# A change to a kernel

A Trainium2 kernel in raw Bass. Each change is traced through the code before it is run; then its result is given, and at the end why.

## The inputs

The reference program's inputs, by name, type and shape:

~~~text
r_strength: float32 [512, 4, 4]
r_x: float32 [512, 256]
L0_rec_er_W1: float32 [256, 256]
L0_rec_er_b1: float32 [256]
L0_rec_er_g1: float32 [256]
L0_rec_er_be1: float32 [256]
L0_rec_er_W2: float32 [2048, 256]
L0_rec_er_b2: float32 [2048]
L0_rec_ei_W1: float32 [256, 256]
L0_rec_ei_b1: float32 [256]
L0_rec_ei_g1: float32 [256]
L0_rec_ei_be1: float32 [256]
L0_rec_ei_W2: float32 [2048, 256]
L0_rec_ei_b2: float32 [2048]
L0_rec_Wq_r: float32 [512, 512]
L0_rec_bq_r: float32 [512]
L0_rec_Wq_i: float32 [512, 512]
L0_rec_bq_i: float32 [512]
L0_rec_Wk_r: float32 [512, 512]
L0_rec_bk_r: float32 [512]
L0_rec_Wk_i: float32 [512, 512]
L0_rec_bk_i: float32 [512]
L0_rec_Wv_r: float32 [512, 512]
L0_rec_bv_r: float32 [512]
L0_rec_Wv_i: float32 [512, 512]
L0_rec_bv_i: float32 [512]
L0_rec_Wo_r: float32 [512, 512]
L0_rec_bo_r: float32 [512]
L0_rec_Wo_i: float32 [512, 512]
L0_rec_bo_i: float32 [512]
L0_rec_int_Wr: float32 [4, 512, 512]
L0_rec_int_Wi: float32 [4, 512, 512]
L0_rec_meas_Mr: float32 [512, 512]
L0_rec_meas_Mi: float32 [512, 512]
L0_rec_post_W: float32 [512, 512]
L0_rec_post_b: float32 [512]
L0_rec_post_g: float32 [512]
L0_rec_post_be: float32 [512]
~~~

## The kernel

This version passes the check below. Parts that the changes do not touch are left out, as marked.

~~~python
from contextlib import ExitStack
import concourse.bass as bass
from concourse import mybir
ALU = mybir.AluOpType
ACT = mybir.ActivationFunctionType
AX = mybir.AxisListType
F32 = mybir.dt.float32
BF16 = mybir.dt.bfloat16
P = 128
B, IN, HID, D, N, OUT, H = 512, 256, 256, 512, 4, 512, 8
HALVES = 2
HB = B // HALVES
BT = B // P
KH = HID // P
KD = D // P
C = H // 2
G = HB // 32
BANKS = 8
SLOTS = 3
SLOT = 2048
DW = 3
AHEAD = 2
TINY = 1e-37
EPS = 1e-5
SCALE = (D // H) ** -0.5
def timeline():
    steps = [("enc",), ("encT",)]
    for h in range(HALVES):
# ... lines 29 to 45 left out
        for et in range(KD):
            steps += [("inter", h, et, 0)]
            if et:
                steps += [("cosines", h, et - 1)]
            steps += [("inter", h, et, 1)]
            if et:
                steps += [("super", h, et - 1)]
    return steps + [("cosines", 1, KD - 1), ("meas", 0), ("super", 1, KD - 1), ("amp", 0), ("square", 1), ("meas", 1),
                    ("norm", 1), ("amp", 1), ("rnorm", 1), ("post", 0), ("post", 1)]
def tiles_of(step):
# ... lines 56 to 68 left out
        for np_ in range(2):
# ... lines 70 to 72 left out
    if s == "score":
        return [(("score", *a, g), "sq_ready", 1) for g in range(G)]
    if s == "value":
        return [(("value", *a, 0), "vr_ready", 1), (("value", *a, 1), "vi_ready", 1)]
    if s == "mix":
        return [(("mix", *a, c), "mix_by_dve" if c % 2 else "mix_by_act", 4) for c in range(C)]
    if s == "attn_out":
        return [(("attn_out", *a, et, ri), "ai_ready" if ri else "ar_ready", 1) for et in range(KD) for ri in range(2)]
    if s == "inter":
        return [(("inter", *a, 0), "rr_ready", 1), (("inter", *a, 1), "ri_ready", 2), (("inter", *a, 2), "ri_ready", 1)]
    if s == "norm":
        return [(("norm", *a), "norm_read", 1)]
    if s == "meas":
        out = []
        for op in range(2):
            out += [(("meas", *a, op, 0), "mrr_ready", 1), (("meas", *a, op, 1), "m_ready", 2), (("meas", *a, op, 2), "m_ready", 1)]
        return out
    if s == "post":
        return [(("post", *a, bt), "post_sum", 1) for bt in range(HB // P)]
    return []
def loads_of(step):
    s, a = step[0], step[1:]
    if s == "nodes":
        return [("W2", 0, a[1]), ("W2", 1, a[1])]
    if s == "qk":
        return [("Wqk", a[1])]
    if s == "value" and a[1] == 0:
        return [("Wv", 0), ("Wv", 1)]
    if s == "attn_out" and a[1] == 0:
        return [("Wo", 0), ("Wo", 1)]
    if s == "inter":
        return [("Wint", a[1], a[2])]
    if s == "meas" and a[0] == 0:
        return [("M", 0), ("M", 1)]
    if s == "post" and a[0] == 0:
        return [("Wp",)]
    return []
def build(nc, out, xT, w1, w2r, w2i, wqk, wvr, wvi, wor, woi, wint, mr, mi, wp, cols, rows, ident, mask, strength):
# ... lines 111 to 114 left out
        for key, sem, k in tiles_of(st):
# ... lines 116 to 140 left out
    with ExitStack() as ctx:
        def sb(name, shape, dt=F32):
            return ctx.enter_context(nc.sbuf_tensor(name, shape, dt))
        ps = [ctx.enter_context(nc.psum_tensor(f"bank{i}", [P, 512], F32)) for i in range(BANKS)]
        sems = {}
        def sem(name):
            if name not in sems:
                sems[name] = ctx.enter_context(nc.semaphore(name))
            return sems[name]
        ring = sb("ring", [P, SLOTS, SLOT])
        dw = sb("dw", [P, DW, 1024])
        X = sb("X", [P, 12288])
        Y = sb("Y", [P, 8192])
        T = sb("T", [P, 72 * 256])
        hT = sb("hT", [P, 2, KH, B])
        sq = sb("sq", [P, 2, 512])
# ... lines 157 to 162 left out
        small = sb("small", [P, 40])
        rnorm = sb("rnorm", [P, 2 * HALVES])
        ssum0 = sb("ssum0", [P, KD, HB])
        Q = X[:, 0:8192].rearrange("p (u h v q) -> p u h v q", u=2, h=2, v=2)
        K = X[:, 8192:12288].rearrange("p (u h q) -> p u h q", u=2, h=2)
        A = X[:].rearrange("p (r k n b) -> p r k n b", r=3, k=KD, n=N)
        S = Y[:].rearrange("p (e k q) -> p e k q", e=2, k=KD)
        S_node = Y[:].rearrange("p (e k g n b) -> p e k n g b", e=2, k=KD, g=G, n=N)
        MX = Y[:].rearrange("p (r c q) -> p r c q", r=2, c=C)
        def A_rows(r, k, rh):
            return A[:, r, k, :, rh * P:(rh + 1) * P].rearrange("p n (g b) -> p n g b", g=4)
        def t(kb, size):
            return T[:, kb * 256:kb * 256 + size]
        V = t(0, 8192).rearrange("p (g c f) -> p g c f", g=G, c=C)
        PR = t(32, 4096).rearrange("p (u q b) -> p u q b", u=4, q=32)
        sm = [t(48 + j, 256) for j in range(8)]
        st_bc = t(0, 4096).rearrange("p (s b) -> p s b", s=16)
        yq = [Y[:, j * 2048:(j + 1) * 2048] for j in range(4)]
        RI2 = [[z.rearrange("p (r n b) -> p r n b", r=2, n=N) for z in half]
               for half in ((yq[0], yq[1], yq[2], t(16, 2048)), (yq[0], yq[1], t(16, 2048), yq[0]))]
        zsq2 = [[z.rearrange("p (r q) -> p r q", r=2) for z in half]
                for half in ((yq[3], yq[3], yq[3], t(24, 2048)), (yq[2],) * KD)]
        n2 = t(32, 1024)
        y0 = t(36, 1024)
        y2 = t(40, 1024)
        pr = t(24, 3072).rearrange("p (r k b) -> p r k b", r=2, k=6)
        cc = t(36, 1536).rearrange("p (k b) -> p k b", k=6)
        PL = t(24, 1536).rearrange("p (k b) -> p k b", k=6)
        PU = t(30, 1536).rearrange("p (k b) -> p k b", k=6)
        prod = t(44, 2048).rearrange("p (r n b) -> p r n b", r=2, n=N)
        U = t(44, 2048).rearrange("p (r n b) -> p r n b", r=2, n=N)
        Efl = T[:, 52 * 256:54 * 256].bitcast(BF16).rearrange("p (n b) -> p n b", n=N)
        Eij = T[:, 56 * 256:59 * 256].bitcast(BF16).rearrange("p (k b) -> p k b", k=6)
        Wt = t(59, 1024).rearrange("p (n b) -> p n b", n=N)
        SUP2 = [z.rearrange("p (r k b) -> p r k b", r=2, k=KD) for z in (t(64, 2048), yq[3])]
        xs = t(0, 1024).rearrange("p (k b) -> p k b", k=2)
        w1s = t(4, 1024).rearrange("p (e k o) -> p e k o", e=2, k=2)
        b1s = t(8, 512)
        hs = t(10, 2048).rearrange("p (u f) -> p u f", u=BT)
        hn = t(18, 2048).rearrange("p (u f) -> p u f", u=BT)
        stat = t(26, 48).rearrange("p (u e s) -> p u e s", u=BT, e=2)
        aggr = t(27, 16).rearrange("p (u e s) -> p u e s", u=BT, e=2)
        ev = [t(28 + j, 8).rearrange("p (u e) -> p u e", u=BT) for j in range(4)]
# ... lines 206 to 221 left out
        def bias(name, j, lo=0, hi=P):
            return col[lo:hi, bcol[name] + j:bcol[name] + j + 1]
        def slot(st, ld):
            return ring[:, load_at[(st, ld)] % SLOTS, :]
        def unit(*key):
            return dw[:, unit_at[key] % DW, :]
        def bank(key):
            return ps[number[key] % BANKS][:, :]
        def full(eng, key):
            eng.wait_ge(sem("tile_full"), number[key] + 1)
        def read_of(eng, key):
            s, n = emptied[number[key]]
            eng.wait_ge(sem(s), n)
        NV, NA, NP, NR = 21, 4, 8, 3
        sup_index = lambda h, et: h * KD + et
        def superposed(eng, tiles):
            eng.wait_ge(sem("sup_v"), NV * tiles)
            eng.wait_ge(sem("sup_p"), NP * tiles)
            eng.wait_ge(sem("sup_r"), NR * tiles)
        def weighted_sum(eng, h, et, r, name, before):
            z = prod[:, r]
            eng.tensor_tensor(z, RI2[h][et][:, r], Wt[:], ALU.mult).then_inc(sem(name), 1)
            eng.wait_ge(sem(name), before + 1)
            eng.tensor_tensor(z[:, 0:2], z[:, 0:2], z[:, 2:4], ALU.add).then_inc(sem(name), 1)
            eng.wait_ge(sem(name), before + 2)
            eng.tensor_tensor(SUP2[h][:, r, et], z[:, 0], z[:, 1], ALU.add).then_inc(sem(name), 1)
        def ssum(eng, h, et):
            ks = slice(0, KD) if et is None else slice(et, et + 1)
            s2 = ssum2[h]
            if h:
                full(eng, ("inter", h, KD - 1, 1, 2))
                superposed(eng, sup_index(h, et) + 1)
            eng.tensor_tensor(s2[:, ks], SUP2[h][:, 0, ks], SUP2[h][:, 1, ks], ALU.add).then_inc(sem("ssum_ready"), 1)
        block = ctx.enter_context(nc.Block())
        @block.sync
        def _(sp):
# ... lines 258 to 261 left out
            sp.dma_start(msk[:], mask).then_inc(sem("in_const"), 16)
            src = {"W2": lambda e, np_: (w2r, w2i)[e][:, np_, :], "Wqk": lambda c: wqk[:, c, :],
                   "Wv": lambda r: (wvr, wvi)[r], "Wo": lambda r: (wor, woi)[r],
                   "Wint": lambda et, np_: wint[:, et, np_, :], "M": lambda r: (mr, mi)[r], "Wp": lambda: wp}
            for n, (st, ld) in enumerate(loads):
                if n >= SLOTS:
                    sp.wait_ge(sem("tile_full"), last_tile[last_use[n - SLOTS]] + 1)
                    if last_use[n - SLOTS][0] == "inter":
                        sp.wait_ge(sem("dw_ready"), max(v for k, v in unit_at.items() if k[0] == last_use[n - SLOTS]) + 1)
                sp.dma_start(ring[:, n % SLOTS, :], src[ld[0]](*ld[1:])).then_inc(sem(f"slot{n % SLOTS}"), 16)
# ... lines 272 to 274 left out
            def begin(key):
                n = number[key]
                if n >= BANKS:
                    s, k = emptied[n - BANKS]
                    pe.wait_ge(sem(s), k)
            def norm(h):
                key = ("norm", h)
                begin(key)
                pe.wait_ge(sem("supsq_ready"), h + 1)
                for bt in range(2):
                    for k in range(KD):
                        mm = pe.matmul(bank(key)[:, 2 * bt:2 * bt + 2], ssq1[:, k, bt * P:(bt + 1) * P], ones[:, 0:2],
                                       start=k == 0, stop=k == KD - 1)
                mm.then_inc(sem("tile_full"), 1)
# ... lines 289 to 301 left out
                    mm.then_inc(sem("tile_full"), 1)
            def weights(st, ld):
                n = load_at[(st, ld)]
                if n not in seen:
                    seen.add(n)
                    pe.wait_ge(sem(f"slot{n % SLOTS}"), 16 * (n // SLOTS + 1))
                return slot(st, ld)
# ... lines 309 to 319 left out
                        mm.then_inc(sem("tile_full"), 1)
# ... lines 321 to 328 left out
                        mm.then_inc(sem("tile_full"), 1)
# ... lines 330 to 343 left out
                                mm.then_inc(sem("tile_full"), 1)
# ... lines 345 to 357 left out
                            mm.then_inc(sem("tile_full"), 1)
# ... lines 359 to 368 left out
                        mm.then_inc(sem("tile_full"), 1)
# ... lines 370 to 378 left out
                        mm.then_inc(sem("tile_full"), 1)
# ... lines 380 to 394 left out
                        mm.then_inc(sem("tile_full"), 1)
# ... lines 396 to 408 left out
                            mm.then_inc(sem("tile_full"), 1)
# ... lines 410 to 427 left out
                        mm.then_inc(sem("tile_full"), 1)
# ... lines 429 to 458 left out
                        mm.then_inc(sem("tile_full"), 1)
        @block.scalar
        def _(act):
            act.dma_start(xs[:], xT).then_inc(sem("in_x"), 16)
            act.wait_ge(sem("in_const"), 48)
            for st in steps:
# ... lines 465 to 477 left out
                if s == "nodes":
                    h, np_ = a
                    if h and np_ == 0:
                        superposed(act, sup_index(h - 1, KD - 2) + 1)
                    for n in (2 * np_, 2 * np_ + 1):
                        for dp in range(2):
                            key = ("nodes", h, 0, n, dp)
                            full(act, key)
                            for d in range(2):
                                act.activation(S_node[:, 0, 2 * dp + d, n], bank(key)[:, d * HB:(d + 1) * HB].rearrange("p (g b) -> p g b", g=G), ACT.Identity,
                                               bias=bias("b2r", 4 * n + 2 * dp + d)).then_inc(sem("sr_ready"), 1)
                if s == "qk":
                    h, c = a
                    if h == 0 and c == 0:
                        act.wait_ge(sem("ncol_ready"), 1)
                    for np_ in range(2):
                        nn = slice(np_ * 512, (np_ + 1) * 512)
                        key = ("qk", h, c, np_, "kr")
                        full(act, key)
                        src = bank(key)
                        u = c % 2
                        act.activation(K[0:64, u, 0, nn], src[0:64], ACT.Identity, bias=bias("bkr", c, 0, 64)).then_inc(sem("qk_by_act"), 1)
                        act.activation(K[64:128, u, 1, nn], src[64:128], ACT.Identity, bias=bias("bkr", c, 64, 128)).then_inc(sem("qk_by_act"), 1)
                        key = ("qk", h, c, np_, "qr")
                        full(act, key)
                        src = bank(key)
                        act.activation(Q[0:64, u, 0, 0, nn], src[0:64], ACT.Identity, bias=bias("bqr", c, 0, 64)).then_inc(sem("qk_by_act"), 1)
                        act.activation(Q[64:128, u, 0, 1, nn], src[0:64], ACT.Identity, bias=ncol[0:64, c:c + 1], scale=-1.0).then_inc(sem("qk_by_act"), 1)
                        act.activation(Q[64:128, u, 1, 0, nn], src[64:128], ACT.Identity, bias=bias("bqr", c, 64, 128)).then_inc(sem("qk_by_act"), 1)
                        act.activation(Q[0:64, u, 1, 1, nn], src[64:128], ACT.Identity, bias=ncol[64:128, c:c + 1], scale=-1.0).then_inc(sem("qk_by_act"), 1)
                if s == "score":
                    h, c = a
                    if h and c == 0:
                        act.wait_ge(sem("ri_ready"), 6 * KD * h)
                    for g in range(G):
                        i = (h * C + c) * G + g
                        full(act, ("score", h, c, g))
                        if i >= 2:
                            act.wait_ge(sem("diag_ready"), i - 1)
                        act.activation(sq[:, i % 2, :], bank(("score", h, c, g)), ACT.Square).then_inc(sem("sq_ready"), 1)
                if s == "value":
                    h, g = a
                    if g == 0 and h:
                        superposed(act, KD * h)
                        act.wait_ge(sem("supsq_ready"), h)
                        read_of(act, ("norm", h - 1))
                    key = ("value", h, g, 0)
                    full(act, key)
                    dst = V[:, g].rearrange("p c (u f) -> p c u f", u=4)[:, :, 0:4:3, :]
                    act.activation(dst, bank(key).rearrange("p (c u f) -> p c u f", c=C, u=2), ACT.Copy).then_inc(sem("vr_ready"), 1)
                if s == "softmax":
                    (h,) = a
# ... lines 530 to 533 left out
                if s == "mix":
                    h, gp = a
                    for c in range(0, C, 2):
                        key = ("mix", h, gp, c)
                        full(act, key)
                        for x, lo, r in ((0, 0, 0), (0, 64, 1), (1, 0, 1), (1, 64, 0)):
                            src = bank(key)[lo:lo + 64, x * 256:(x + 1) * 256]
                            dst = MX[lo:lo + 64, r, c, gp * 256:(gp + 1) * 256]
                            act.activation(dst, src, ACT.Identity, bias=bias("bvi" if r else "bvr", c, lo, lo + 64)).then_inc(sem("mix_by_act"), 1)
                if s == "attn_out":
                    h, np_ = a
                    for et in range(KD):
                        key = ("attn_out", h, np_, et, 0)
                        full(act, key)
                        act.activation(A_rows(0, et, np_), bank(key).rearrange("p (g n b) -> p n g b", g=4, n=N),
                                       ACT.Identity, bias=bias("bor", et)).then_inc(sem("ar_ready"), 1)
                if s == "inter":
                    h, et, np_ = a
                    key = ("inter", h, et, np_, 0)
                    full(act, key)
                    i = 2 * sup_index(h, et) + np_
                    if i >= 2:
                        act.wait_ge(sem("ri_ready"), 3 * i - 3)
                    if et == 0:
                        act.wait_ge(sem("diag_ready"), (h + 1) * C * G)
                    act.activation(sq[:, i % 2, :], bank(key), ACT.Copy).then_inc(sem("rr_ready"), 1)
                if s == "cosines":
                    h, et = a
                    q = sup_index(h, et)
                    RI = RI2[h][et]
                    act.wait_ge(sem("ri_ready"), 6 * q + 6)
                    if q:
                        if (h, et) == (0, KD - 1):
                            act.wait_ge(sem("sup_v"), NV * q)
                        else:
                            act.wait_ge(sem("sup_v"), NV * (q - 1) + 1)
                    act.activation(zsq2[h][et], RI.rearrange("p r n b -> p r (n b)"), ACT.Square).then_inc(sem("sup_a"), 1)
                    act.wait_ge(sem("sup_v"), NV * q + 1)
                    act.activation(y0, n2, ACT.Abs_reciprocal_sqrt).then_inc(sem("sup_a"), 1)
                    act.wait_ge(sem("sup_a"), NA * q + 2)
                    act.activation(y2, y0, ACT.Square).then_inc(sem("sup_a"), 1)
                    act.wait_ge(sem("in_s"), 16 * h + 16)
                    if q:
                        superposed(act, q)
                    act.activation(Wt[:], st_bc[:, 0:16:5, :], ACT.Copy).then_inc(sem("sup_a"), 1)
                if s == "square":
                    (h,) = a
                    superposed(act, KD * (h + 1))
                    act.activation(ssq[:], SUP2[h].rearrange("p r k b -> p r (k b)"), ACT.Square).then_inc(sem("norm_a"), 1)
                if s == "rnorm":
                    (h,) = a
                    act.wait_ge(sem("norm_v"), 4 * h + 1)
                    act.activation(small[:, 12:14], small[:, 10:12], ACT.Abs_reciprocal_sqrt).then_inc(sem("norm_a"), 1)
                if s == "meas":
                    (h,) = a
                    for op in range(2):
                        key = ("meas", h, op, 0)
                        full(act, key)
                        if h == 0:
                            act.wait_ge(sem("ri_ready"), 6 * KD * HALVES)
                        else:
                            act.wait_ge(sem("m_ready"), 3 * op + 3)
                        act.activation(sq[:, op, :], bank(key), ACT.Copy).then_inc(sem("mrr_ready"), 1)
                if s == "amp":
                    (h,) = a
                    act.wait_ge(sem("m_ready"), 6 * h + 6)
                    if h:
                        act.wait_ge(sem("amp_v"), 1)
                    act.activation(msq[:], MRI2[h].rearrange("p r o b -> p r (o b)"), ACT.Square).then_inc(sem("amp_a"), 1)
# ... lines 603 to 618 left out
        def _(dve):
            done = {}
            def mark(ins, name):
                done[name] = done.get(name, 0) + 1
                ins.then_inc(sem(name), 1)
                return done[name]
            def step(ins, name):
                dve.wait_ge(sem(name), mark(ins, name))
            def refine(y, x, y_, name, tmp):
                step(dve.tensor_tensor(tmp, y_, y_, ALU.mult), name)
                step(dve.scalar_tensor_tensor(tmp, tmp, -0.5, x, ALU.mult, ALU.mult), name)
                return dve.scalar_tensor_tensor(y, tmp, 1.5, y_, ALU.add, ALU.mult)
            def rnorms(h):
                full(dve, ("norm", h))
                dve.tensor_copy(small[:, 34:36], bank(("norm", h))[:, 0:4:2]).then_inc(sem("norm_read"), 1)
                dve.wait_ge(sem("norm_read"), h + 1)
                step(dve.tensor_scalar(small[:, 10:12], small[:, 34:36], 1e-8, None, ALU.add), "norm_v")
                dve.wait_ge(sem("norm_a"), 2 * h + 2)
                step(refine(rnorm[:, 2 * h:2 * h + 2], small[:, 10:12], small[:, 12:14], "norm_v", small[:, 34:36]), "norm_v")
            def complex_parts(dst, u, key, name, before):
                halves = lambda z: z.rearrange("p (n b) -> p n b", n=2)
                rr = halves(sq[:, u, :])
                full(dve, (*key, 1))
                dve.tensor_tensor(dst[:, 0], rr, halves(bank((*key, 1))), ALU.subtract).then_inc(sem(name), 1)
                dve.tensor_tensor(dst[:, 1], rr, halves(bank((*key, 1))), ALU.add).then_inc(sem(name), 1)
                full(dve, (*key, 2))
                dve.wait_ge(sem(name), before + 2)
                dve.tensor_tensor(dst[:, 1], halves(bank((*key, 2))), dst[:, 1], ALU.subtract).then_inc(sem(name), 1)
            dve.memset(ones[:], 1.0).then_inc(sem("ones_ready"), 1)
            dve.wait_ge(sem("in_b1"), 16)
            dve.wait_ge(sem("in_const"), 48)
            dve.tensor_scalar(ncol[:], col[:, bcol["bqr"]:bcol["bqr"] + 4], -1.0, None, ALU.mult).then_inc(sem("ncol_ready"), 1)
            for st in steps:
                s, a = st[0], st[1:]
# ... lines 653 to 684 left out
                if s == "qk":
                    h, c = a
                    u = c % 2
                    for np_ in range(2):
# ... lines 689 to 698 left out
                        for dst, (x, bb) in ((Q[0:64, u, 1, 0, nn], lo), (Q[64:128, u, 1, 1, nn], lo),
                                             (Q[64:128, u, 0, 0, nn], hi), (Q[0:64, u, 0, 1, nn], hi)):
                            dve.tensor_scalar(dst, x, bb, None, ALU.add).then_inc(sem("qk_by_dve"), 1)
                if s == "score":
                    h, c = a
                    for g in range(G):
# ... lines 705 to 708 left out
                        dve.tensor_reduce(diag[:, g, c * 8:(c + 1) * 8], sq[:, i % 2, :].rearrange("p (x v n b) -> p x v n b", x=2, v=2, n=N)[:, :, 0],
                                          AX.X, ALU.add).then_inc(sem("diag_ready"), 1)
                if s == "value":
                    h, g = a
# ... lines 713 to 718 left out
                    src = bank(key).rearrange("p (c u f) -> p c u f", c=C, u=2)
                    dve.tensor_copy(dst, src).then_inc(sem("vi_ready"), 1)
                if s == "softmax":
                    (h,) = a
                    X0 = sm[6].rearrange("p (g m q) -> p g m q", g=2, m=4)
                    dve.wait_ge(sem("diag_ready"), (h + 1) * C * G)
                    for m in range(4):
                        for gq in range(4):
# ... lines 727 to 752 left out
                if s == "mix":
                    h, gp = a
                    def spread(g):
                        wk = sm[6].rearrange("p (g q) -> p g q", g=G)
                        if g >= 4:
                            full(dve, ("mix", h, g // 2 - 2, C - 1))
                        dve.tensor_tensor(PR[:, g % 4], wk[:, g].unsqueeze(2).to_broadcast([P, 32, 32]),
                                          msk[:].unsqueeze(1).to_broadcast([P, 32, 32]), ALU.mult).then_inc(sem("prob_by_dve"), 1)
                    if gp == 0:
                        spread(1)
                        spread(3)
                    for c in range(1, C, 2):
                        key = ("mix", h, gp, c)
                        full(dve, key)
                        for x, lo, r in ((0, 0, 0), (0, 64, 1), (1, 0, 1), (1, 64, 0)):
                            src = bank(key)[lo:lo + 64, x * 256:(x + 1) * 256]
                            dst = MX[lo:lo + 64, r, c, gp * 256:(gp + 1) * 256]
                            dve.tensor_scalar(dst, src, bias("bvi" if r else "bvr", c, lo, lo + 64), None, ALU.add).then_inc(sem("mix_by_dve"), 1)
                    if 2 * gp + 5 < G:
                        spread(2 * gp + 5)
                if s == "attn_out":
                    h, np_ = a
                    for et in range(KD):
                        key = ("attn_out", h, np_, et, 1)
                        full(dve, key)
                        dve.tensor_scalar(A_rows(1, et, np_), bank(key).rearrange("p (g n b) -> p n g b", g=4, n=N),
                                          bias("boi", et), None, ALU.add).then_inc(sem("ai_ready"), 1)
                if s == "inter":
                    h, et, np_ = a
                    i = 2 * sup_index(h, et) + np_
                    dve.wait_ge(sem("rr_ready"), i + 1)
                    if np_ == 0 and sup_index(h, et) >= 3:
                        superposed(dve, sup_index(h, et) - 2)
                    complex_parts(RI2[h][et][:, :, 2 * np_:2 * np_ + 2, :], i % 2, ("inter", h, et, np_), "ri_ready", 3 * i)
                if s == "cosines":
                    h, et = a
                    q = sup_index(h, et)
                    RI = RI2[h][et]
                    dve.wait_ge(sem("sup_a"), NA * q + 1)
                    dve.wait_ge(sem("ri_ready"), 6 * q + 6)
                    zsq = zsq2[h][et]
                    mark(dve.scalar_tensor_tensor(n2, zsq[:, 0], TINY, zsq[:, 1], ALU.max, ALU.add), "sup_v")
                    dve.wait_ge(sem("sup_v"), done["sup_v"])
                    step(dve.tensor_scalar(Efl[:], n2.rearrange("p (n b) -> p n b", n=N), TINY, None, ALU.is_le), "sup_v")
                    o = 0
                    for k in (1, 2, 3):
                        mark(dve.tensor_tensor(Eij[:, o:o + 4 - k, :], Efl[:, 0:4 - k, :], Efl[:, k:4, :], ALU.add), "sup_v")
                        o += 4 - k
                    dve.wait_ge(sem("sup_v"), NV * q + 5)
                    dve.wait_ge(sem("sup_a"), NA * q + 3)
                    step(dve.scalar_tensor_tensor(y2, y2, -0.5, n2, ALU.mult, ALU.mult), "sup_v")
                    step(dve.scalar_tensor_tensor(y0, y2, 1.5, y0, ALU.add, ALU.mult), "sup_v")
                    if q:
                        superposed(dve, q)
                    step(dve.tensor_tensor(U[:].rearrange("p r n b -> p r (n b)"), RI[:].rearrange("p r n b -> p r (n b)"),
                                           y0.unsqueeze(1).to_broadcast([P, 2, 1024]), ALU.mult), "sup_v")
                    mark(dve.tensor_tensor(pr[:, :, 0:3, :], U[:, :, 0:3, :], U[:, :, 1:4, :], ALU.mult), "sup_v")
                    mark(dve.tensor_tensor(pr[:, 0, 3:5, :], U[:, 0, 0:2, :], U[:, 0, 2:4, :], ALU.mult), "sup_v")
                    dve.wait_ge(sem("sup_v"), done["sup_v"])
                    dve.wait_ge(sem("sup_p"), NP * q + 2)
                    step(dve.tensor_tensor(cc[:], pr[:, 0], Eij[:], ALU.add), "sup_v")
                    step(dve.tensor_tensor(cc[:], cc[:], pr[:, 1], ALU.add), "sup_v")
                if s == "super":
                    h, et = a
                    q = sup_index(h, et)
                    RI = RI2[h][et]
                    o = 0
                    for k in (1, 2, 3):
                        low = st_bc[:, 4 * k:4 * k + 5 * (3 - k) + 1:5, :]
                        mark(dve.tensor_tensor(PL[:, o:o + 4 - k, :], cc[:, o:o + 4 - k, :], low, ALU.mult), "sup_v")
                        o += 4 - k
                    dve.wait_ge(sem("sup_v"), done["sup_v"])
                    dve.wait_ge(sem("sup_a"), NA * q + 4)
                    o = 0
                    for k in (1, 2, 3):
                        step(dve.tensor_tensor(Wt[:, 0:4 - k, :], Wt[:, 0:4 - k, :], PL[:, o:o + 4 - k, :], ALU.add), "sup_v")
                        o += 4 - k
                    dve.wait_ge(sem("sup_p"), NP * q + 5)
                    o = 0
                    for k in (1, 2, 3):
                        step(dve.tensor_tensor(Wt[:, k:4, :], Wt[:, k:4, :], PU[:, o:o + 4 - k, :], ALU.add), "sup_v")
                        o += 4 - k
                    assert done["sup_v"] == NV * (q + 1), done["sup_v"]
                    if et == KD - 1:
                        weighted_sum(dve, h, et, 0, "sup_r", NR * q)
                        if h:
                            ssum(dve, h, et)
                if s == "square":
                    (h,) = a
                    if h == 0:
                        superposed(dve, KD)
                        ssum(dve, h, None)
                    dve.wait_ge(sem("norm_a"), 2 * h + 1)
# ... lines 846 to 848 left out
                if s == "meas":
                    (h,) = a
                    for op in range(2):
                        dve.wait_ge(sem("mrr_ready"), 2 * h + op + 1)
                        complex_parts(MRI2[h][:, :, 2 * op:2 * op + 2, :], op, ("meas", h, op), "m_ready", 6 * h + 3 * op)
                if s == "amp":
                    (h,) = a
                    dve.wait_ge(sem("amp_a"), 3 * h + 1)
                    step(dve.scalar_tensor_tensor(m2, msq[:, 0], TINY, msq[:, 1], ALU.max, ALU.add), "amp_v")
                    dve.wait_ge(sem("amp_a"), 3 * h + 3)
                    step(dve.scalar_tensor_tensor(my2, my2, -0.5, m2, ALU.mult, ALU.mult), "amp_v")
                    step(dve.scalar_tensor_tensor(my, my2, 1.5, my, ALU.add, ALU.mult), "amp_v")
                    dve.tensor_tensor(amp2[h], m2, my, ALU.mult).then_inc(sem("amp_ready"), 1)
                    dve.wait_ge(sem("amp_ready"), h + 1)
                if s == "post":
                    (h,) = a
                    dve.wait_ge(sem("in_post"), 16)
                    for bt in range(2):
                        i = 2 * h + bt
                        key = ("post", h, bt)
                        full(dve, key)
                        dve.scalar_tensor_tensor(pos[:, i, :], bank(key), rnorm[:, i:i + 1], prow[:, 0], ALU.mult, ALU.add).then_inc(sem("post_sum"), 1)
                        dve.wait_ge(sem("post_sum"), i + 1)
                        step(dve.bn_stats(small[:, 28:34], pos[:, i, :]), "post_s")
# ... lines 873 to 883 left out
        def _(pool):
            pool.wait_ge(sem("in_const"), 48)
            derived = [0]
            def derive(n):
                st, j, _ = units[n]
                if n >= DW:
                    pool.wait_ge(sem("tile_full"), units[n - DW][2] + 1)
                part = []
                for ld in loads_of(st):
                    k = load_at[(st, ld)]
                    pool.wait_ge(sem(f"slot{k % SLOTS}"), 16 * (k // SLOTS + 1))
                    w = ring[:, k % SLOTS, :]
                    if st[0] == "inter":
# ... lines 897 to 900 left out
                d = dw[:, n % DW, :].rearrange("p (a f) -> p a f", a=part[0].shape[1])
                pool.tensor_tensor(d, part[0], part[1], ALU.add).then_inc(sem("dw_ready"), 1)
            def derive_upto(n):
                while derived[0] <= n:
                    derive(derived[0])
                    derived[0] += 1
            for at_, st in enumerate(steps):
                s, a = st[0], st[1:]
                if s == "score":
                    h, c = a
                    for g in range(G):
                        i = (h * C + c) * G + g
                        v = sq[:, i % 2, :].rearrange("p (x v q) -> p x v q", x=2, v=2)
                        pool.wait_ge(sem("sq_ready"), i + 1)
                        pool.tensor_tensor(v[:, :, 0], v[:, :, 0], v[:, :, 1], ALU.add).then_inc(sem("masked"), 1)
                        pool.wait_ge(sem("masked"), 2 * i + 1)
                        m = v[:, :, 0].rearrange("p x (n b) -> p x n b", n=N)
                        pool.tensor_tensor(m, m, msk[:].unsqueeze(1).unsqueeze(1).to_broadcast([P, 2, N, 32]), ALU.mult).then_inc(sem("masked"), 1)
                if s == "mix":
                    h, gp = a
                    def spread(g):
                        wk = sm[6].rearrange("p (g q) -> p g q", g=G)
                        if g >= 4:
                            full(pool, ("mix", h, g // 2 - 2, C - 1))
                        pool.wait_ge(sem("smx_out"), 16 * (h + 1))
                        pool.tensor_tensor(PR[:, g % 4], wk[:, g].unsqueeze(2).to_broadcast([P, 32, 32]),
                                           msk[:].unsqueeze(1).to_broadcast([P, 32, 32]), ALU.mult).then_inc(sem("prob_by_pool"), 1)
                    if gp == 0:
                        spread(0)
# ... lines 930 to 932 left out
                    if gp == G // 2 - 1:
                        full(pool, ("mix", h, G // 2 - 1, C - 1))
                        pool.dma_start(st_bc[:], strength[0:1, :, h * HB:(h + 1) * HB].to_broadcast([P, 16, HB])).then_inc(sem("in_s"), 16)
                if s == "attn_out":
                    h, np_ = a
                    for et in range(KD):
                        i = (h * 2 + np_) * KD + et + 1
                        pool.wait_ge(sem("ar_ready"), i)
                        pool.wait_ge(sem("ai_ready"), i)
                        bb = slice(np_ * P, (np_ + 1) * P)
                        pool.tensor_tensor(A[:, 2, et, :, bb], A[:, 0, et, :, bb], A[:, 1, et, :, bb], ALU.add).then_inc(sem("asum_ready"), 1)
                    if np_ == 0:
                        derive_upto(unit_at[(("inter", h, 0, 0), 0)])
                if s == "inter":
                    h, et, np_ = a
                    if (et, np_) == (KD - 1, 1) and h == HALVES - 1:
                        derive_upto(len(units) - 1)
                    derive_upto(min(unit_at[(st, 0)] + AHEAD, unit_at[(("inter", h, KD - 1, 1), 0)]))
                if s == "cosines":
                    h, et = a
                    q = sup_index(h, et)
                    pool.wait_ge(sem("sup_v"), NV * q + 8)
                    pool.tensor_tensor(pr[:, 1, 3:5, :], U[:, 1, 0:2, :], U[:, 1, 2:4, :], ALU.mult).then_inc(sem("sup_p"), 1)
                    pool.tensor_tensor(pr[:, :, 5, :], U[:, :, 0, :], U[:, :, 3, :], ALU.mult).then_inc(sem("sup_p"), 1)
                if s == "super":
                    h, et = a
                    q = sup_index(h, et)
                    pool.wait_ge(sem("sup_v"), NV * q + 12)
                    pool.wait_ge(sem("in_s"), 16 * h + 16)
                    o = 0
                    for k in (1, 2, 3):
                        up = st_bc[:, k:k + 5 * (3 - k) + 1:5, :]
                        pool.tensor_tensor(PU[:, o:o + 4 - k, :], cc[:, o:o + 4 - k, :], up, ALU.mult).then_inc(sem("sup_p"), 1)
                        o += 4 - k
                    pool.wait_ge(sem("sup_v"), NV * (q + 1))
                    if et < KD - 1:
                        weighted_sum(pool, h, et, 0, "sup_r", NR * q)
                    weighted_sum(pool, h, et, 1, "sup_p", NP * q + 5)
                if s == "amp" and a[0] == 0:
                    superposed(pool, HALVES * KD)
                    pool.wait_ge(sem("supsq_ready"), HALVES)
                    pool.dma_start(prow[:], rows[0:1, 512:2048].rearrange("o (j f) -> o j f", j=3).to_broadcast([P, 3, 512])).then_inc(sem("in_post"), 16)
                if s == "meas" and a[0] == 0:
                    for et in range(KD - 1):
                        ssum(pool, 1, et)
def kernel(r_strength, r_x, **w):
    import numpy as np
# ... lines 980 to 982 left out
    def tiles(m):
        k, n = m.shape
        return m.reshape(k // P, P, n).transpose(1, 0, 2)
    def turned(v):
        return v.reshape(*v.shape[:-1], -1, 2, 64)[..., ::-1, :].reshape(v.shape)
    def columns(v):
        return v.reshape(-1, P).T
    def w2(m):
        m = m.T.reshape(KH, P, 2, 2, D)
        return m.transpose(1, 2, 0, 3, 4).reshape(P, 2, -1)
    qk = np.stack([tiles(m) for m in (g["Wq_r"].T, turned(g["Wq_i"].T), g["Wk_r"].T, turned(g["Wk_i"].T))], 1)
    qk = qk.reshape(P, 4, KD, C, P).transpose(0, 3, 1, 2, 4).reshape(P, C, -1)
    vi = g["Wv_i"].T
    inter = np.stack([g["int_Wr"], g["int_Wi"]], 1)
    inter = inter.reshape(2, 2, 2, KD, P, KD, P)
    inter = inter.transpose(6, 3, 0, 1, 2, 5, 4).reshape(P, KD, 2, -1)
    cols = np.concatenate(
        [columns(g["er_b2"]), columns(g["ei_b2"]), columns(g["bq_r"]), columns(turned(g["bq_i"])), columns(g["bk_r"]),
# ... lines 1001 to 1004 left out
    arrays = {
# ... lines 1006 to 1013 left out
        "mask": np.tile(np.eye(32, dtype=np.float32), (4, 1)),
# ... lines 1015 to 1018 left out
    for name, arr in arrays.items():
        sent[f"in_{name}"] = np.ascontiguousarray(arr)
        args[name] = nc.dram_tensor(f"in_{name}", arr.shape, mybir.dt.from_np(arr.dtype), kind="ExternalInput").ap()
    out = nc.dram_tensor("out", (B, OUT), F32, kind="ExternalOutput").ap()
# ... lines 1023 to 1026 left out
~~~

## The check

Each version is built for the chip and then run in the instruction-level simulator with its race detector on. The run must end, and the outputs must be finite and agree with the reference within bounds. A version can fail by a data race, a semaphore race, a deadlock, NaN or inf, wrong values, a read of memory that it has not written, or a refusal by the build. The simulator fills memory that was never written with NaN and refuses most reads of bytes that still belong to an earlier tile.

## Change 1, to the kernel above

~~~diff
--- before.py
+++ after.py
@@ -79,7 +79,7 @@
     if s == "attn_out":
         return [(("attn_out", *a, et, ri), "ai_ready" if ri else "ar_ready", 1) for et in range(KD) for ri in range(2)]
     if s == "inter":
-        return [(("inter", *a, 0), "rr_ready", 1), (("inter", *a, 1), "ri_ready", 2), (("inter", *a, 2), "ri_ready", 1)]
+        return [(("inter", *a, 0), "rr_ready", 1), (("inter", *a, 1), "rr_ready", 1), (("inter", *a, 2), "i_ready", 1)]
     if s == "norm":
         return [(("norm", *a), "norm_read", 1)]
     if s == "meas":
@@ -187,13 +187,11 @@
         y2 = t(40, 1024)
         pr = t(24, 3072).rearrange("p (r k b) -> p r k b", r=2, k=6)
         cc = t(36, 1536).rearrange("p (k b) -> p k b", k=6)
-        PL = t(24, 1536).rearrange("p (k b) -> p k b", k=6)
-        PU = t(30, 1536).rearrange("p (k b) -> p k b", k=6)
         prod = t(44, 2048).rearrange("p (r n b) -> p r n b", r=2, n=N)
         U = t(44, 2048).rearrange("p (r n b) -> p r n b", r=2, n=N)
         Efl = T[:, 52 * 256:54 * 256].bitcast(BF16).rearrange("p (n b) -> p n b", n=N)
         Eij = T[:, 56 * 256:59 * 256].bitcast(BF16).rearrange("p (k b) -> p k b", k=6)
-        Wt = t(59, 1024).rearrange("p (n b) -> p n b", n=N)
+        Wt, W1, W2 = (t(x, 1024).rearrange("p (n b) -> p n b", n=N) for x in (59, 24, 28))
         SUP2 = [z.rearrange("p (r k b) -> p r k b", r=2, k=KD) for z in (t(64, 2048), yq[3])]
         xs = t(0, 1024).rearrange("p (k b) -> p k b", k=2)
         w1s = t(4, 1024).rearrange("p (e k o) -> p e k o", e=2, k=2)
@@ -232,12 +230,16 @@
         def read_of(eng, key):
             s, n = emptied[number[key]]
             eng.wait_ge(sem(s), n)
-        NV, NA, NP, NR = 21, 4, 8, 3
+        NV, NA, NP, NR = 17, 3, 9, 3
         sup_index = lambda h, et: h * KD + et
         def superposed(eng, tiles):
             eng.wait_ge(sem("sup_v"), NV * tiles)
             eng.wait_ge(sem("sup_p"), NP * tiles)
             eng.wait_ge(sem("sup_r"), NR * tiles)
+        def weighted(eng, dst, k, up):
+            o = (0, 3, 5)[k - 1]
+            s_ij = st_bc[:, k:k + 5 * (3 - k) + 1:5, :] if up else st_bc[:, 4 * k:4 * k + 5 * (3 - k) + 1:5, :]
+            return eng.tensor_tensor(dst[:, k:N] if up else dst[:, 0:N - k], cc[:, o:o + N - k, :], s_ij, ALU.mult)
         def weighted_sum(eng, h, et, r, name, before):
             z = prod[:, r]
             eng.tensor_tensor(z, RI2[h][et][:, r], Wt[:], ALU.mult).then_inc(sem(name), 1)
@@ -508,7 +510,7 @@
                 if s == "score":
                     h, c = a
                     if h and c == 0:
-                        act.wait_ge(sem("ri_ready"), 6 * KD * h)
+                        act.wait_ge(sem("r_ready"), 2 * KD * h)
                     for g in range(G):
                         i = (h * C + c) * G + g
                         full(act, ("score", h, c, g))
@@ -549,19 +551,26 @@
                                        ACT.Identity, bias=bias("bor", et)).then_inc(sem("ar_ready"), 1)
                 if s == "inter":
                     h, et, np_ = a
-                    key = ("inter", h, et, np_, 0)
-                    full(act, key)
                     i = 2 * sup_index(h, et) + np_
-                    if i >= 2:
-                        act.wait_ge(sem("ri_ready"), 3 * i - 3)
-                    if et == 0:
-                        act.wait_ge(sem("diag_ready"), (h + 1) * C * G)
-                    act.activation(sq[:, i % 2, :], bank(key), ACT.Copy).then_inc(sem("rr_ready"), 1)
+                    for q in range(2):
+                        full(act, ("inter", h, et, np_, q))
+                        if q == 0:
+                            if i >= 2:
+                                act.wait_ge(sem("r_ready"), i - 1)
+                            if et == 0:
+                                act.wait_ge(sem("diag_ready"), (h + 1) * C * G)
+                            dst = sq[:, i % 2, :].rearrange("p (n b) -> p n b", n=2)
+                        else:
+                            if np_ == 0 and sup_index(h, et) >= 3:
+                                superposed(act, sup_index(h, et) - 2)
+                            dst = RI2[h][et][:, 0, 2 * np_:2 * np_ + 2, :]
+                        act.activation(dst, bank(("inter", h, et, np_, q)).rearrange("p (n b) -> p n b", n=2), ACT.Copy).then_inc(sem("rr_ready"), 1)
                 if s == "cosines":
                     h, et = a
                     q = sup_index(h, et)
                     RI = RI2[h][et]
-                    act.wait_ge(sem("ri_ready"), 6 * q + 6)
+                    act.wait_ge(sem("r_ready"), 2 * q + 2)
+                    act.wait_ge(sem("i_ready"), 2 * q + 2)
                     if q:
                         if (h, et) == (0, KD - 1):
                             act.wait_ge(sem("sup_v"), NV * q)
@@ -572,10 +581,6 @@
                     act.activation(y0, n2, ACT.Abs_reciprocal_sqrt).then_inc(sem("sup_a"), 1)
                     act.wait_ge(sem("sup_a"), NA * q + 2)
                     act.activation(y2, y0, ACT.Square).then_inc(sem("sup_a"), 1)
-                    act.wait_ge(sem("in_s"), 16 * h + 16)
-                    if q:
-                        superposed(act, q)
-                    act.activation(Wt[:], st_bc[:, 0:16:5, :], ACT.Copy).then_inc(sem("sup_a"), 1)
                 if s == "square":
                     (h,) = a
                     superposed(act, KD * (h + 1))
@@ -590,7 +595,7 @@
                         key = ("meas", h, op, 0)
                         full(act, key)
                         if h == 0:
-                            act.wait_ge(sem("ri_ready"), 6 * KD * HALVES)
+                            act.wait_ge(sem("r_ready"), 2 * KD * HALVES)
                         else:
                             act.wait_ge(sem("m_ready"), 3 * op + 3)
                         act.activation(sq[:, op, :], bank(key), ACT.Copy).then_inc(sem("mrr_ready"), 1)
@@ -780,16 +785,21 @@
                 if s == "inter":
                     h, et, np_ = a
                     i = 2 * sup_index(h, et) + np_
-                    dve.wait_ge(sem("rr_ready"), i + 1)
+                    dve.wait_ge(sem("rr_ready"), 2 * i + 2)
                     if np_ == 0 and sup_index(h, et) >= 3:
                         superposed(dve, sup_index(h, et) - 2)
-                    complex_parts(RI2[h][et][:, :, 2 * np_:2 * np_ + 2, :], i % 2, ("inter", h, et, np_), "ri_ready", 3 * i)
+                    R, I = (RI2[h][et][:, r, 2 * np_:2 * np_ + 2, :] for r in range(2))
+                    dve.tensor_tensor(I, sq[:, i % 2, :].rearrange("p (n b) -> p n b", n=2), R, ALU.add).then_inc(sem("rr_ii_ready"), 1)
+                    full(dve, ("inter", h, et, np_, 2))
+                    dve.wait_ge(sem("rr_ii_ready"), i + 1)
+                    dve.tensor_tensor(I, bank(("inter", h, et, np_, 2)).rearrange("p (n b) -> p n b", n=2), I, ALU.subtract).then_inc(sem("i_ready"), 1)
                 if s == "cosines":
                     h, et = a
                     q = sup_index(h, et)
                     RI = RI2[h][et]
                     dve.wait_ge(sem("sup_a"), NA * q + 1)
-                    dve.wait_ge(sem("ri_ready"), 6 * q + 6)
+                    dve.wait_ge(sem("r_ready"), 2 * q + 2)
+                    dve.wait_ge(sem("i_ready"), 2 * q + 2)
                     zsq = zsq2[h][et]
                     mark(dve.scalar_tensor_tensor(n2, zsq[:, 0], TINY, zsq[:, 1], ALU.max, ALU.add), "sup_v")
                     dve.wait_ge(sem("sup_v"), done["sup_v"])
@@ -816,22 +826,18 @@
                     h, et = a
                     q = sup_index(h, et)
                     RI = RI2[h][et]
-                    o = 0
-                    for k in (1, 2, 3):
-                        low = st_bc[:, 4 * k:4 * k + 5 * (3 - k) + 1:5, :]
-                        mark(dve.tensor_tensor(PL[:, o:o + 4 - k, :], cc[:, o:o + 4 - k, :], low, ALU.mult), "sup_v")
-                        o += 4 - k
+                    if q:
+                        superposed(dve, q)
+                    dve.wait_ge(sem("in_s"), 16 * h + 16)
+                    mark(weighted(dve, Wt, 1, False), "sup_v")
+                    mark(weighted(dve, W1, 2, False), "sup_v")
                     dve.wait_ge(sem("sup_v"), done["sup_v"])
-                    dve.wait_ge(sem("sup_a"), NA * q + 4)
-                    o = 0
-                    for k in (1, 2, 3):
-                        step(dve.tensor_tensor(Wt[:, 0:4 - k, :], Wt[:, 0:4 - k, :], PL[:, o:o + 4 - k, :], ALU.add), "sup_v")
-                        o += 4 - k
-                    dve.wait_ge(sem("sup_p"), NP * q + 5)
-                    o = 0
-                    for k in (1, 2, 3):
-                        step(dve.tensor_tensor(Wt[:, k:4, :], Wt[:, k:4, :], PU[:, o:o + 4 - k, :], ALU.add), "sup_v")
-                        o += 4 - k
+                    dve.wait_ge(sem("sup_p"), NP * q + 3)
+                    step(dve.tensor_tensor(Wt[:], Wt[:], st_bc[:, 0:16:5, :], ALU.add), "sup_v")
+                    dve.wait_ge(sem("sup_p"), NP * q + 4)
+                    step(dve.tensor_tensor(Wt[:], Wt[:], W1[:], ALU.add), "sup_v")
+                    dve.wait_ge(sem("sup_p"), NP * q + 6)
+                    step(dve.tensor_tensor(Wt[:], Wt[:], W2[:], ALU.add), "sup_v")
                     assert done["sup_v"] == NV * (q + 1), done["sup_v"]
                     if et == KD - 1:
                         weighted_sum(dve, h, et, 0, "sup_r", NR * q)
@@ -948,6 +954,10 @@
                     if (et, np_) == (KD - 1, 1) and h == HALVES - 1:
                         derive_upto(len(units) - 1)
                     derive_upto(min(unit_at[(st, 0)] + AHEAD, unit_at[(("inter", h, KD - 1, 1), 0)]))
+                    i = 2 * sup_index(h, et) + np_
+                    R = RI2[h][et][:, 0, 2 * np_:2 * np_ + 2, :]
+                    pool.wait_ge(sem("rr_ii_ready"), i + 1)
+                    pool.tensor_tensor(R, sq[:, i % 2, :].rearrange("p (n b) -> p n b", n=2), R, ALU.subtract).then_inc(sem("r_ready"), 1)
                 if s == "cosines":
                     h, et = a
                     q = sup_index(h, et)
@@ -959,15 +969,14 @@
                     q = sup_index(h, et)
                     pool.wait_ge(sem("sup_v"), NV * q + 12)
                     pool.wait_ge(sem("in_s"), 16 * h + 16)
-                    o = 0
-                    for k in (1, 2, 3):
-                        up = st_bc[:, k:k + 5 * (3 - k) + 1:5, :]
-                        pool.tensor_tensor(PU[:, o:o + 4 - k, :], cc[:, o:o + 4 - k, :], up, ALU.mult).then_inc(sem("sup_p"), 1)
-                        o += 4 - k
+                    if q:
+                        superposed(pool, q)
+                    for dst, k, up in ((Wt, 3, True), (W1, 2, True), (W2, 1, True), (W2, 3, False)):
+                        weighted(pool, dst, k, up).then_inc(sem("sup_p"), 1)
                     pool.wait_ge(sem("sup_v"), NV * (q + 1))
                     if et < KD - 1:
                         weighted_sum(pool, h, et, 0, "sup_r", NR * q)
-                    weighted_sum(pool, h, et, 1, "sup_p", NP * q + 5)
+                    weighted_sum(pool, h, et, 1, "sup_p", NP * q + 6)
                 if s == "amp" and a[0] == 0:
                     superposed(pool, HALVES * KD)
                     pool.wait_ge(sem("supsq_ready"), HALVES)
~~~

### Trace

1. Inventory, in diff order.
 - `tiles_of`: bank releases become `rr_ready` (tiles 0, 1) and `i_ready` (tile 2).
 - `PL`, `PU` go; `W1` = T units 24..28, `W2` = 28..32, `Wt` stays 59..63.
 - Constants become NV 17, NA 3, NP 9, NR 3; helper `weighted` is new.
 - ACT: score wait on `r_ready`; inter copies tile 0 to `sq` and tile 1 to `RI2[..., 0]`; cosines loses the `Wt` copy with its `in_s` and `superposed` waits; meas waits on `r_ready`.
 - DVE: inter makes only the imaginary part; cosines waits change; super is rewritten.
 - Pool: inter adds R = sq - R; super writes four products; `before` is NP*q+6.

2. Arithmetic of inter. Before: R = rr - ii, I = tile2 - (rr + ii). Now ACT puts rr in `sq` and ii in R. DVE does `I = sq + R`, then `I = bank - I`. Pool does `R = sq - R`. The results are the same. Shapes are [P,2,256] throughout. Pool touches SBUF only, ACT and DVE read different banks, and DVE's two SBUF inputs both start at partition 0.

3. Order inside one inter trip. At i=0 ACT raises `rr_ready` to 1 and 2; DVE waits 2, raises `rr_ii_ready` to 1, and waits on that 1 before its second write to I. Pool waits 1 and then overwrites R, so DVE's read of R has completed. At i=7 the DVE wait is 16 and the pool wait 8; at i=15 they are 32 and 16. The totals match 16 trips.

4. Can ACT refill `sq` while pool or DVE still reads it? At i=2 ACT waits `r_ready` >= 1, which is pool's trip 0, itself behind DVE's read in trip 0. At i=15 it waits 14, pool's trip 13, on the same slot. For h=1 score it waits 8, trips 0 to 7. For meas 0 it waits 16, all trips. Every reader is covered.

5. Bank release: three tiles per trip. Tile 0 is free at `rr_ready` 2i+1, tile 1 at 2i+2, tile 2 at `i_ready` i+1. ACT raises `rr_ready` in that order from one FIFO queue, and the increments ride on the reading instructions. Each count names one read.

6. Does ACT's new write to R hit live data? Trips with sup_index 0, 1, 2 write yq[0..2], where `MX` lay. PE read `MX` in attn_out; the Trainium skill (TensorE page) states that matmuls complete in program order, so `tile_full` of an inter tile covers those reads. Index 3 writes units 16..24, part of `V`, read by earlier mix matmuls. Index 4 reuses yq[0] after `superposed(2)`; 5 reuses yq[1] after 3 tiles; 6 reuses 16..24 after 4, past index 3; 7 reuses yq[0] after 5, past index 4. The new ACT wait carries exactly these values.

7. Counts. DVE cosines: n2 1, Efl 2, Eij 3 to 5, y2 6, y0 7, U 8, pr 9 and 10, cc 11 and 12. Super adds two marks and three steps, giving 17. ACT: zsq, y0, y2, giving 3; DVE's `NA * q + 3` is y2. Pool: 2 + 4 + 3 = 9, and the weighted sum starts from 6. `sup_r` stays 3. At q=7 the assertion expects 136 = 17*8.

8. Coverage of the three sums. Wt: DVE k=1 low fills 0..2, pool k=3 up fills 3. W1: DVE k=2 low fills 0..1, pool k=2 up fills 2..3. W2: pool k=1 up fills 1..3, k=3 low fills 0. All six products plus the diagonal `st_bc[:, 0:16:5]` enter. Slices for k=3 are 3:4:5 and 12:13:5, one row each; offsets 0, 3, 5 match cc. DVE waits `sup_p` +3, +4, +6 before reading Wt, W1, W2, and its own two marks are waited as well. No unwritten row is read.

9. W1 and W2 lie on `pr` (24..36). Is `pr` still read? Its last read is mark 12. DVE stepped on it and pool waits NV*q+12; pool's own `pr` writes were waited by DVE at NP*q+2 before that. For the next tile DVE writes `pr` after its steps on W1 and W2, and pool behind NV*(q+1)+8. ACT's zsq for (0,3) lands on 24..32: it waits `sup_v` 51, after DVE consumed W2 of q=2. Closed.

10. Reuse of Wt across tiles: the previous weighted sums read it, in pool for real and imaginary, in DVE for real at et=3. Both new writers wait `superposed(q)`, which counts `sup_p` and `sup_r`.

11. ACT lost `superposed(act, q)`. Was y0 or y2 (36..44) relying on it against cc (36..42)? Pool reads cc in its four products. ACT writes y0 only after NV*q+1, and DVE reached that after waiting for pool's sixth increment of the previous tile. For amp 0, ACT waits `m_ready` 6; DVE reaches meas after cosines of q=7, which contains `superposed(dve, 7)`. That order is regained. The `st_bc` users now wait `in_s` 16h+16 themselves, and ACT no longer reads it there. The h=1 load follows value, whose ACT part waits for four superposed tiles.

12. Readers of RI: ACT zsq and DVE U wait `r_ready` and `i_ready` 2q+2. Pool's weighted sums come behind `sup_v` NV*(q+1), hence behind both.

13. Deadlock? Pool at trip i first derives up to unit i+2, which needs the PE tile of unit i-1. That tile needs releases of about trip i-3 from ACT and DVE, and ACT at i-1 needs pool trip i-3. All are earlier. Pool then waits DVE trip i, which needs ACT trip i, which needs pool trip i-2. At i=15 the remaining units are derived before `r_ready` 16; their M loads wait on earlier Wint uses. With two 1024-wide halves of M (inferred from the sizes) the tile waits reach only inter trips 13 and 14. Exact unit construction is partly left out (derive, timeline, measure). DVE cosines wait for pool's inter work, which precedes cosines on pool's queue.

14. No `ri_ready` consumer survives in the printed lines; unseen lines are not judged. The riskiest new access is pool's in-place R beside DVE's read of R, closed by `pool.wait_ge(sem("rr_ii_ready"), i + 1)`. No fault found; the forecast is a pass, with residual risk in left-out overlays and unit order.

Verdict before the run: it passes the check (chance of passing: 90 in 100).

### Result

The version passed the check.

## Why change 1 passed

A near version failed with a data race:

~~~text
RaceCondition: Single-core race (core 0)
READ(T) without proper synchronization with prior op WRITE(T) that updates in_s to 16, but this READ only waited on in_s >= 0. The prior op is SDMA packets on SWDGE queue 0 (qPoolDynamic) engines 0,1,2,3,4,5,6,7,8,9,10,11,12,13,14,15 (#0 on engine 0).
Prior Instruction I-4224 :  PL DMACopy wait:S[tile_full]>=120 out=[dt.float32@T_set:[[18432, 128], [256, 16], [1, 256]]] in=[dt.float32@in_strength_set:[[0, 128], [512, 16], [1, 256]]] queue=qPoolDynamic mode=Copy oob_is_err=True cce_op=AluOpType.bypass single_packet=False ant_dge_precooked=False  update:S[in_s]+=16
[cut]
~~~

From that version to this one:

~~~diff
--- before.py
+++ after.py
@@ -829,8 +829,8 @@
                     if q:
                         superposed(dve, q)
+                    dve.wait_ge(sem("in_s"), 16 * h + 16)
                     mark(weighted(dve, Wt, 1, False), "sup_v")
                     mark(weighted(dve, W1, 2, False), "sup_v")
                     dve.wait_ge(sem("sup_v"), done["sup_v"])
-                    dve.wait_ge(sem("in_s"), 16 * h + 16)
                     dve.wait_ge(sem("sup_p"), NP * q + 3)
                     step(dve.tensor_tensor(Wt[:], Wt[:], st_bc[:, 0:16:5, :], ALU.add), "sup_v")
~~~

The place most easily broken is DVE's first read of `st_bc`, which pool fills by DMA under `in_s`. In the kernel before the change, ACT's cosines ran `act.wait_ge(sem("in_s"), 16 * h + 16)`. ACT's next inter trip then raised `rr_ready`, which DVE awaited before super. That indirect order protected DVE's `low` reads, and it disappears with the removed `Wt` copy.

Change 1 gives DVE its own `dve.wait_ge(sem("in_s"), 16 * h + 16)`, placed before `mark(weighted(dve, Wt, 1, False), "sup_v")`. `weighted` reads `st_bc` as `s_ij`, so the wait must precede both marks. The near version has that wait after them.

Its message names the DMA I-4224, which writes 16 × 256 elements of T per partition and raises `in_s` by 16, and a READ that "only waited on in_s >= 0". The printed message does not name the reader; it is likely the first `weighted` product at h=0. DVE's earlier wait `NP * q + 2` is met by pool's cosines products, which come before pool's own `in_s` wait in super, so it gives no order. The deciding rule, that a read needs proper synchronization with the prior DMA write, here a wait meeting the DMA's increment, comes from the message. The Trainium skill's DMA page likewise says that only the full 16 means the data landed.

On a chip. No chip run of this version is shown, and a pass in the simulator leaves that open.

The trace in hindsight. The forecast was right. Step 11 decided it: "The st_bc users now wait `in_s` 16h+16 themselves". It does not quote DVE's line or note that it stands before both products. Step 14 ranked pool's in-place R as riskiest, while the near run shows a failure at the `st_bc` read.

Recounted: 12 + 2 + 3 = 17, 2 + 4 + 3 = 9, 17*8 = 136, and `NV*q` = 51 at q=3.

Step 13 rested on left-out unit construction and a guessed width of M; step 11 could not see the amp buffers. The pass settles the doubts about deadlock and overlays for the simulated run only.

To carry over. When an engine's copy is removed together with its DMA wait, check whether another engine's reads of that buffer were ordered only through it, and that each remaining reader waits before its first read.
